# A change to a kernel

A Trainium2 kernel in raw Bass. Each change is traced through the code before it is run; then its result is given, and at the end why.

## The inputs

From the reference program:

~~~python
kernel_name = 'mk_gnn_ffn_d1_gnn_r8_0d0028'
~~~

The reference program's inputs, by name, type and shape:

~~~text
x: float32 [1250, 512]
src: int32 [20000]
dst: int32 [20000]
L0_gnn_W_l: float32 [512, 512]
L0_gnn_b_l: float32 [512]
L0_gnn_W_r: float32 [512, 512]
L0_gnn_gamma: float32 [512]
L0_gnn_beta: float32 [512]
L0_ffn_gate_w: float32 [4, 512]
L0_ffn_gate_b: float32 [4]
L0_ffn_ln1_w: float32 [4, 512]
L0_ffn_ln1_b: float32 [4, 512]
L0_ffn_in_proj_w: float32 [4, 1536, 512]
L0_ffn_in_proj_b: float32 [4, 1536]
L0_ffn_out_proj_w: float32 [4, 512, 512]
L0_ffn_out_proj_b: float32 [4, 512]
L0_ffn_ln2_w: float32 [4, 512]
L0_ffn_ln2_b: float32 [4, 512]
L0_ffn_mlp_w1: float32 [4, 256, 512]
L0_ffn_mlp_b1: float32 [4, 256]
L0_ffn_mlp_w2: float32 [4, 512, 256]
L0_ffn_mlp_b2: float32 [4, 512]
~~~

## The kernel

This version passes the check below. Parts that the changes do not touch are left out, as marked.

~~~python
from contextlib import ExitStack
import concourse.bass as bass
from concourse import mybir
F32 = mybir.dt.float32
F16 = mybir.dt.float16
I32 = mybir.dt.int32
ALU = mybir.AluOpType
ACT = mybir.ActivationFunctionType
AX = mybir.AxisListType
N = 1250
D = 512
P = 128
TT = 125
NT = N // TT
NB = 5
BW = N // NB
KC = D // P
E_EDGES = 20000
NCH = E_EDGES // TT
G = 8
NG = NCH // G
GS = 5
GH = G // 2
EPS = 1e-5
NE = 4
LB = 256
LW = NB * LB
DS = D + 2
BIG = 32768.0
LIST = 1536
H = 8
HD = D // H
HID = 256
NTL = LW // P
W_QKV = 0
W_OUT = KC * 3 * D
W_1 = W_OUT + KC * D
W_2 = W_1 + KC * HID
WCOLS = W_2 + HID // P * D
WP = 1024
WB = 5
NWP = WCOLS // WP
QKV_P, OUT_P, W1_P = (W_OUT - W_QKV) // WP, W_1 // WP, W_2 // WP
L1W, L1B, BQ, BK, BV, L2W, L2B, B1 = 0, 4, 8, 12, 16, 20, 24, 28
NPAR = 30
MARK = HD
SHIFT = 96
NPB = 4
FAR = -30000.0
class Tally:
    def __init__(self, engine, name, start=0):
        self.engine = engine
        self.reg = engine.alloc_register(name)
        engine.reg_mov(self.reg, start)
        self.off = 0
    def at(self, k):
        return self.engine.snap(self.reg) + (self.off + k)
    def skip(self, n):
        self.off += n
    def settle(self):
        if self.off:
            self.engine.reg_add(self.reg, self.reg, self.off)
        self.off = 0
def spans_of(nb):
    return [(c0, min(512, nb * LB - c0)) for c0 in range(0, nb * LB, 512)]
def scores_beside(nx, i):
    first = nx // 6 if nx > 4 else nx // 4
    return [k for k in (2 * (i - first), 2 * (i - first) + 1) if 0 <= k < nx]
def row_beside(nx):
    return min(nx - 1, nx // 6 + nx // 2 + 3)
def settle(self):
        if self.off:
            self.engine.reg_add(self.reg, self.reg, self.off)
        self.off = 0
def settle(tallies):
    for t in tallies:
        t.settle()
def program(nc, x, src, dst, gnn_w, gnn_par, gate_w, gate_b, ew, epar_d, erow, out):
    stack = ExitStack()
    with stack:
        def sem(name):
            return stack.enter_context(nc.semaphore(name))
        def sb(name, shape, dt, where=None):
            return (where or stack).enter_context(nc.sbuf_tensor(name, shape, dt))
        def dram(name, shape, dt):
            return nc.dram_tensor(name, shape, dt, kind="Internal").ap()
        marks_dram = dram("marks_dram", (NE, 2, 2, LW), F16)
        es = dram("es", (NE * LIST, D), F32)
        x2_dram = dram("x2_dram", (N, D), F32)
        lists = dram("lists", (NE * LIST, DS), F32)
        ident = sb("ident", [P, P], F32)
        nblocks = sb("nblocks", [1, NE], I32)
        slots = sb("slots", [TT, NT, 2], I32)
        probs = sb("probs", [TT, NT, 2], F32)
        x2_mem = sb("x2_mem", [P, NTL * DS], F32)
        x2 = x2_mem[0:TT, 0:NT * D].rearrange("p (t d) -> p t d", t=NT)
        w_raw = x2_mem[:, 0:2 * KC * D]
        banks = [stack.enter_context(nc.psum_tensor(f"bank{i}", [P, 512], F32)) for i in range(8)]
# ... lines 99 to 112 left out
        iota = sb("iota", [TT, N], F16, gnn)
# ... lines 114 to 145 left out
        q_hi = sb("q_hi", [P, 2, LW], F16)
        k_hi = sb("k_hi", [P, 2, LW], F16)
        v_head = sb("v_head", [P, 2, NTL, P], F32)
        zero_row = sb("zero_row", [P, D], F32)
        l2half = sb("l2half", [P, NTL], F32)
        route = ExitStack()
        rows = sb("rows", [TT, NT, DS], F32, route)
# ... lines 153 to 166 left out
        gap = sb("gap", [TT, 4, NT], F32, route)
        tri = sb("tri", [TT, TT], F16, route)
        ones_r = sb("ones_r", [TT, P], F16, route)
        before = sb("before", [TT, 2, NE, NT], F32, route)
        tile_sum = sb("tile_sum", [P, 2, NE, NT], F32, route)
        tile_base = sb("tile_base", [P, 2, NE, NT + 1], F32, route)
# ... lines 173 to 193 left out
        v_stat = x2_mem[:, :].rearrange("p (t d) -> p t d", t=NTL)
        v_rows = v_stat[:, :, 0:D]
        probs_t = sb("probs_t", [P, NPB, 512], F32)
        oT = [sb(f"oT{i}", [P, H // 2, LW], F16) for i in range(2)]
        n2 = sb("n2", [P, 2, D], F32)
        t32 = sb("t32", [P, 2, 512], F32)
        halves = sb("halves", [P, 2, 2, LW], F16)
        row_par = sb("row_par", [P, 2, D], F32)
        den = sb("den", [P, LW], F32)
        o_pair = sb("o_pair", [P, LW], F32)
        mx = sb("mx", [P, 2, NTL, 3], F32)
        neg_max = sb("neg_max", [P, 2, NTL], F16)
        l2st = sb("l2st", [P, NTL, 6], F32)
        l2mv = sb("l2mv", [P, NTL, 2], F32)
        l2r = sb("l2r", [P, NTL], F32)
        pp, sbk, stb, pvb = banks[0:2], banks[2:4], banks[4:6], banks[6:8]
        s_x = [sem(f"s_xin{t}") for t in range(NT)]
        s_edges = sem("s_edges")
        s_gw = sem("s_gw")
# ... lines 213 to 254 left out
        s_x2out = sem("s_x2out")
# ... lines 256 to 260 left out
        s_idle = sem("s_idle")
# ... lines 262 to 266 left out
        s_rp = sem("s_rp")
        s_nr = [sem(f"s_nr{b}") for b in range(NB)]
        s_xr = sem("s_xr")
        s_es = [sem(f"s_es{b}") for b in range(NB)]
        s_esz = sem("s_esz")
        s_stored = sem("s_stored")
        s_econst = sem("s_econst")
        s_pp = sem("s_pp")
        s_taken = sem("s_taken")
# ... lines 276 to 287 left out
        s_xb = sem("s_xb")
        s_l2v = sem("s_l2v")
        s_l2r = sem("s_l2r")
        s_n1 = sem("s_n1")
        s_n2 = sem("s_n2")
        s_fin = sem("s_fin")
        s_g = [sem(f"s_g{i}") for i in range(2)]
        s_xy = [sem(f"s_xy{i}") for i in range(2)]
        s_y = sem("s_y")
        s_yout = [sem(f"s_yout{i}") for i in range(2)]
        s_gate = sem("s_gate")
        s_rmv = sem("s_rmv")
        s_rr = sem("s_rr")
# ... lines 301 to 317 left out
        s_logit = sem("s_logit")
        w_r = w_raw.rearrange("p (m c n) -> p m c n", m=2, c=KC)
        x_t = x.rearrange("(t p) d -> p t d", p=TT)
        x2d_t = x2_dram.rearrange("(t p) d -> p t d", p=TT)
        b_at = [banks[6], banks[7]]
        ab = [banks[0:3], banks[3:6]]
        A_COLS = [(0, 512), (512, 512), (1024, N - 1024)]
        AT_COLS = [(0, 4), (4, 4), (8, 2)]
        block = stack.enter_context(nc.Block())
        @block.sync
        def _(sp):
            def load_piece(e, p):
                if isinstance(e, int):
                    if p >= WB:
                        sp.wait_ge(s_elo, p - WB + 1)
                    rows_of_e = ew[e:e + 1, :, :]
                else:
                    rows_of_e = ew[bass.ds(nc.s_assert_within(e, 0, NE - 1), 1), :, :]
                    sp.wait_ge(s_elo, e * NWP + (p - WB + 1))
                sp.dma_start(w_stage[:, p % WB, :], rows_of_e[:, :, p * WP:(p + 1) * WP].rearrange(
                    "a p n -> (a p) n")).then_inc(s_wst[p % WB], 16)
# ... lines 339 to 347 left out
                sp.dma_start(x_again[:, t % 2, :], x_t[:, t, :]).then_inc(s_xagain[t % 2], 16)
            for t in range(NT):
                sp.wait_ge(s_x2, t + 1)
                sp.dma_start(x2d_t[:, t, :], x2[:, t, :]).then_inc(s_x2out, 16)
            sp.dma_start(gate[:, :], gate_w.partition_broadcast(TT)).then_inc(s_gate, 16)
            sp.dma_start(gate_bias[:, :], gate_b.partition_broadcast(TT)).then_inc(s_gate, 16)
            for p in range(QKV_P):
                load_piece(0, p)
            sp.wait_ge(s_marks, 1)
            sp.dma_start(marks_dram, marks[:, :, :, :]).then_inc(s_marksout, 16)
            sp.wait_ge(s_x2out, 16 * NT)
            sp.wait_ge(s_marksout, 16)
            sp.wait_ge(s_scat, 16 * (2 * NT + 2 * NE))
            sp.sem_inc(s_routed, 1)
            taken = Tally(sp, "sp_taken", 2)
            stored = [Tally(sp, f"sp_stored{b}", 16) for b in range(NB)]
            for b in range(NB):
                sp.sem_inc(s_es[b], 16)
            sp.dma_start(epar[:, :, :], epar_d).then_inc(s_epar, 16)
            sp.wait_ge(s_nblocks, 1)
            sp.wait_ge(s_econst, 9)
            def expert_sp(e, nb):
                for b in range(nb):
                    list_rows = lists[bass.ds(e * LIST + b * LB, LB), :].rearrange("(t p) d -> p t d", p=P)
                    sp.wait_ge(s_es[b], stored[b].at(0))
                    sp.sem_inc(s_idle, 1)
                    sp.dma_start(v_stat[:, 2 * b:2 * b + 2, :],
                                 list_rows).then_inc(s_nr[b], 16)
                for side, m in enumerate((q_hi, k_hi)):
                    for hd in range(2):
                        sp.dma_start(m[MARK:MARK + 2, hd, :], marks_dram[bass.ds(e, 1), side, :, :].rearrange(
                            "a r n -> (a r) n")).then_inc(s_mk, 16)
                sp.dma_start(row_par[:, :, :], erow[bass.ds(e, 1), :, :].partition_broadcast(P)).then_inc(s_rp, 16)
                for p in range(QKV_P, NWP):
                    load_piece(e, p)
                with sp.If(e < NE - 1):
                    for p in range(WB):
                        load_piece(e + 1, p)
                sp.dma_start(es[bass.ds(e * LIST + nb * LB, LIST - nb * LB), :].rearrange("(i p) d -> p i d", p=P),
                             zero_row[:, :].unsqueeze(1).broadcast_to([P, (LIST - nb * LB) // P, D])
                             ).then_inc(s_esz, 16)
                list_rows = lists[bass.ds(e * LIST, nb * LB), 0:D].rearrange("(t p) d -> p t d", p=P)
                sp.wait_ge(s_vh, e * H + H)
                sp.sem_inc(s_idle, 1)
                sp.dma_start(v_rows[:, 0:2 * nb, :], list_rows).then_inc(s_xr, 16)
                with sp.If(e < NE - 1):
                    for p in range(WB, QKV_P):
                        load_piece(e + 1, p)
                nt, ns = 2 * nb, len(spans_of(nb))
                taken.skip(4 * nt + 2 * H * ns + 2 * ns)
                for b in range(nb):
                    es_rows = es[bass.ds(e * LIST + b * LB, LB), :].rearrange("(t p) d -> p t d", p=P)
                    sp.wait_ge(s_taken, taken.at(2 * b + 2))
                    sp.sem_inc(s_idle, 1)
                    sp.dma_start(es_rows, v_rows[:, 2 * b:2 * b + 2, :]).then_inc(s_es[b], 16)
                    stored[b].skip(16)
                taken.skip(nt)
                for r in [taken] + stored:
                    r.settle()
            with sp.Fori(0, NE) as e:
                sp.wait_ge(s_fin, e + 1)
                nb_e = sp.value_load(nblocks[0:1, bass.ds(e, 1)], min_val=1, max_val=NB)
                for nb in range(1, NB + 1):
                    with sp.If(nb_e == nb):
                        expert_sp(e, nb)
            for b in range(NB):
                sp.wait_ge(s_es[b], stored[b].at(0))
                sp.sem_inc(s_idle, 1)
            sp.wait_ge(s_esz, 16 * NE)
            sp.sem_inc(s_stored, 1)
            def x2_again(t):
                sp.dma_start(t32[0:TT, t % 2, :], x2d_t[:, t, :]).then_inc(s_xy[t % 2], 16)
            x2_again(0)
            x2_again(1)
            for t in range(NT):
                sp.wait_ge(s_y, t + 1)
                sp.dma_start(out.rearrange("(t p) d -> p t d", p=TT)[:, t, :], n2[0:TT, t % 2, :]
                             ).then_inc(s_yout[t % 2], 16)
                if t + 2 < NT:
                    x2_again(t + 2)
            for i in range(2):
                sp.wait_ge(s_yout[i], 16 * (NT // 2))
        @block.gpsimd
        def _(pool):
            def low_weights(e, p):
                cols = slice(p * WP, (p + 1) * WP)
                pool.wait_ge(s_ehi, e * NWP + (p + 1))
                nc.gpsimd.tensor_tensor(w16[:, 1, cols], w_stage[:, p % WB, :], w16[:, 0, cols],
                                        ALU.subtract).then_inc(s_elo, 1)
            nc.gpsimd.memset(ident[:, :], 0.0).then_inc(s_pch, 1)
            nc.gpsimd.memset(half[:, :], -0.5).then_inc(s_pch, 1)
# ... lines 439 to 486 left out
            nc.gpsimd.iota(list0[:, :, :], pattern=[[LIST, NE], [0, NT]], base=0, channel_multiplier=0,
                           allow_small_or_imprecise_dtypes=True).then_inc(s_tri, 1)
            nc.gpsimd.iota(pad_iota[:, :, :], pattern=[[LIST, NE], [P, 2]], base=0, channel_multiplier=1,
                           allow_small_or_imprecise_dtypes=True).then_inc(s_tri, 1)
            nc.gpsimd.iota(pos[:, :], pattern=[[1, LW]], base=0, channel_multiplier=0,
                           allow_small_or_imprecise_dtypes=True).then_inc(s_tri, 1)
            pool.wait_ge(s_rpch, 2)
            nc.gpsimd.affine_select(out=tri[:, :], in_=tri[:, :], compare_op=ALU.is_gt, fill=0.0,
                                    base=0, pattern=[[1, TT]], channel_multiplier=-1).then_inc(s_tri, 1)
            pool.wait_ge(s_rmv, 1)
            nc.gpsimd.tensor_tensor(rrstd[:, :], rmv[:, :, 1], minus_half[:, :], ALU.pow).then_inc(s_rr, 1)
            nc.gpsimd.memset(zeros[:, :], 0.0).then_inc(s_zero, 1)
            pool.wait_ge(s_rmv, 2)
            nc.gpsimd.tensor_tensor(rows[:, :, D + 1], rmv[:, :, 1], minus_half[:, :], ALU.pow).then_inc(s_rr, 1)
            for p in range(QKV_P):
                low_weights(0, p)
            nc.gpsimd.tensor_copy(ident_h[:, :], ident[:, :]).then_inc(s_econst, 1)
            nc.gpsimd.memset(q_hi[:, :, :], 0.0).then_inc(s_econst, 1)
            nc.gpsimd.memset(k_hi[:, :, :], 0.0).then_inc(s_econst, 1)
            nc.gpsimd.memset(v_head[:, :, :, :], 1.0).then_inc(s_econst, 1)
            nc.gpsimd.memset(l2half[:, :], -0.5).then_inc(s_econst, 1)
            nc.gpsimd.memset(zero_row[:, :], 0.0).then_inc(s_econst, 1)
            pool.wait_ge(s_econst, 6)
            nc.gpsimd.memset(k_hi[SHIFT:SHIFT + 1, :, :], 1.0).then_inc(s_econst, 3)
            pool.wait_ge(s_econst, 9)
            pool.wait_ge(s_slots, 1)
            pool.wait_ge(s_rn, 1)
            pool.wait_ge(s_rr, 2)
            for t in range(NT):
                for k in range(2):
                    nc.gpsimd.indirect_dma_start(
                        out=lists, out_offset=bass.IndirectOffsetOnAxis(ap=slots[:, t, k:k + 1], axis=0),
                        in_=rows[:, t, :], in_offset=None, bounds_check=NE * LIST - 1,
                        oob_is_err=False).then_inc(s_scat, 16)
            pool.wait_ge(s_zero, 1)
            pool.wait_ge(s_pads, 1)
            for e in range(NE):
                for i in range(2):
                    nc.gpsimd.indirect_dma_start(
                        out=lists, out_offset=bass.IndirectOffsetOnAxis(ap=pad_row[:, e, i:i + 1], axis=0),
                        in_=zeros[:, :], in_offset=None, bounds_check=NE * LIST - 1,
                        oob_is_err=False).then_inc(s_scat, 16)
            pool.wait_ge(s_routed, 1)
            taken = Tally(pool, "pool_taken", 2)
            summed = Tally(pool, "pool_summed", 4)
            normed = Tally(pool, "pool_normed", 0)
            def expert_pool(e, nb):
                spans, nt = spans_of(nb), 2 * nb
                ns = len(spans)
                taken.skip(2 * nt)
                pool.wait_ge(s_taken, taken.at(0))
                taken.settle()
                def copy_values(j, hd):
                    nc.gpsimd.tensor_copy(v_head[:, hd, 0:nt, hd * HD:(hd + 1) * HD],
                                          v_rows[:, 0:nt, bass.ds(j * P + hd * HD, HD)]).then_inc(s_vh, 1)
                def after_head():
                    summed.skip(ns * nt)
                    pool.wait_ge(s_pv, summed.at(0))
                    pool.sem_inc(s_idle, 1)
                for hd in range(2):
                    nc.gpsimd.tensor_copy(v_head[:, hd, 0:nt, hd * HD:(hd + 1) * HD], v_rows[:, 0:nt, hd * HD:(hd + 1) * HD]
                                          ).then_inc(s_vh, 1)
                for p in range(QKV_P, NWP):
                    low_weights(e, p)
                summed.settle()
                with nc.gpsimd.Fori(0, H // 2 - 1) as j:
                    after_head()
                    copy_values(j + 1, 0)
                    after_head()
                    copy_values(j + 1, 1)
                    summed.settle()
                summed.skip(2 * ns * nt)
                pool.wait_ge(s_xr, e * 16 + 16)
                pool.wait_ge(s_rp, e * 16 + 16)
                for t in range(nt):
                    nc.gpsimd.tensor_tensor(v_rows[:, t, :], v_rows[:, t, :], row_par[:, 0, :],
                                            ALU.add).then_inc(s_xb, 1)
                with nc.gpsimd.If(e < NE - 1):
                    for p in range(QKV_P // 2):
                        low_weights(e + 1, p)
                pool.wait_ge(s_l2v, e + 1)
                nc.gpsimd.tensor_tensor(l2r[:, 0:nt], l2mv[:, 0:nt, 1], l2half[:, 0:nt], ALU.pow).then_inc(s_l2r, 1)
                with nc.gpsimd.If(e < NE - 1):
                    for p in range(QKV_P // 2, QKV_P):
                        low_weights(e + 1, p)
                for t in range(nt):
                    pool.wait_ge(s_n2, normed.at(t + 1))
                    nc.gpsimd.tensor_tensor(v_rows[:, t, :], v_rows[:, t, :], row_par[:, 1, :],
                                            ALU.add).then_inc(s_xb, 1)
                normed.skip(nt)
                taken.skip(8 * ns * 2 + 3 * nt + 2 * ns)
                for r in (taken, normed, summed):
                    r.settle()
            with nc.gpsimd.Fori(0, NE) as e:
                nb_e = nc.gpsimd.value_load(nblocks[0:1, bass.ds(e, 1)], min_val=1, max_val=NB)
                for nb in range(1, NB + 1):
                    with nc.gpsimd.If(nb_e == nb):
                        expert_pool(e, nb)
            pool.wait_ge(s_stored, 1)
            for t in range(NT):
                if t >= 2:
                    pool.wait_ge(s_y, t - 1)
                for k in range(2):
                    nc.gpsimd.indirect_dma_start(
                        out=probs_t[0:TT, 2 * (t % 2) + k, :], out_offset=None, in_=es,
                        in_offset=bass.IndirectOffsetOnAxis(ap=slots[:, t, k:k + 1], axis=0),
                        bounds_check=NE * LIST - 1, oob_is_err=False).then_inc(s_g[t % 2], 16)
        @block.scalar
        def _(act):
            def high_weights(e, p):
                act.wait_ge(s_wst[p % WB], e * (16 * NWP // WB) + 16 * (p // WB + 1))
                nc.scalar.copy(w16[:, 0, p * WP:(p + 1) * WP], w_stage[:, p % WB, :]).then_inc(s_ehi, 1)
# ... lines 599 to 611 left out
            def copy_rows(t, u):
                act.wait_ge(s_arow, t + 1)
                for k, (c0, cn) in enumerate(A_COLS):
                    last = nc.scalar.copy(a_row[:, u, c0:c0 + cn], ab[u][k][0:TT, 0:cn])
                last.then_inc(s_acopy, 1)
# ... lines 617 to 702 left out
                def copy_maxima(hd):
                    for s, (c0, cn) in enumerate(spans):
                        act.wait_ge(s_pp, filled.at(s + 1))
                        nc.scalar.copy(q_hi[SHIFT:SHIFT + 1, hd, c0:c0 + cn],
                                       pp[(hd * ns + s) % 2][0:1, 0:cn]).then_inc(s_taken, 1)
                    filled.skip(ns)
# ... lines 709 to 772 left out
        def _(pe):
# ... lines 774 to 888 left out
            PASSES = [(0, 0), (1, 0), (0, 1)]
            def product(bank, lhs, rhs, chunks):
                for n, (a, b) in enumerate(PASSES):
                    for c in range(chunks):
                        last = nc.tensor.matmul(bank, lhs(a, c), rhs(b, c), start=(n == 0 and c == 0),
                                                stop=(n == 2 and c == chunks - 1))
                return last
            def turn(rows_of, t):
                for c in range(KC):
                    last = nc.tensor.transpose(pp[t % 2][:, c * P:(c + 1) * P], rows_of[:, c * P:(c + 1) * P],
                                               ident[:, :])
                last.then_inc(s_pp, 1)
# ... lines 901 to 1057 left out
        def _(dve):
            chain = [0]
            def link(ins):
                chain[0] += 1
                ins.then_inc(s_dch, 1)
                dve.wait_ge(s_dch, chain[0])
# ... lines 1064 to 1157 left out
            for t in range(NT):
# ... lines 1159 to 1162 left out
                nc.vector.tensor_tensor(x2[:, t, :], banks[2 + t % 2][0:TT, :], x_again[:, t % 2, :],
                                        ALU.add).then_inc(s_x2, 1)
            def row_stats(src_rows, stage):
                for t in range(NT):
                    last = nc.vector.bn_stats(rst6[:, t, :], src_rows(t)).then_inc(s_rst, 1)
                for t in range(NT):
                    dve.wait_ge(s_rst, stage * NT + t + 1)
                    last = nc.vector.bn_aggr(rmv[:, t, :], rst6[:, t, :])
                link(last)
                nc.vector.tensor_scalar(rmv[:, :, 1], rmv[:, :, 1], EPS, None, ALU.add).then_inc(s_rmv, 1)
                dve.wait_ge(s_rr, stage + 1)
            dve.wait_ge(s_x2, NT)
            row_stats(lambda t: x2[:, t, :], 0)
            for t in range(NT):
                nc.vector.tensor_scalar(rows[:, t, 0:D], x2[:, t, :], rmv[:, t, 0:1], rrstd[:, t:t + 1],
                                        ALU.subtract, ALU.mult).then_inc(s_xf, 1)
            dve.wait_ge(s_xf, NT)
            row_stats(lambda t: rows[:, t, 0:D], 1)
            nc.vector.tensor_copy(rows[:, :, D], rmv[:, :, 0]).then_inc(s_rn, 1)
            dve.wait_ge(s_gate, 32)
            for t in range(NT):
# ... lines 1184 to 1214 left out
            link(last)
            nc.vector.tensor_tensor(gap[:, 0, :], best[:, 1, :], best[:, 0, :], ALU.subtract).then_inc(s_gap, 1)
            dve.wait_ge(s_ex, 1)
            link(nc.vector.tensor_scalar(gap[:, 2, :], gap[:, 1, :], 1.0, None, ALU.add))
            link(nc.vector.reciprocal(gap[:, 3, :], gap[:, 2, :]))
            nc.vector.tensor_copy(probs[:, :, 0], gap[:, 3, :])
            nc.vector.tensor_tensor(probs[:, :, 1], gap[:, 1, :], gap[:, 3, :], ALU.mult)
            dve.wait_ge(s_pref, 1)
            dve.wait_ge(s_tot, 1)
            nc.vector.tensor_copy(before[:, :, :, :].rearrange("p k e t -> p (k e t)"),
# ... lines 1225 to 1241 left out
            link(last)
            nc.vector.tensor_copy(slots[:, :, :].rearrange("p t k -> p k t"), slot_f[:, :, :]).then_inc(s_slots, 1)
            link(nc.vector.tensor_tensor(total[:, :], tile_base[:, 0, :, NT], tile_base[:, 1, :, NT], ALU.add))
            link(nc.vector.tensor_tensor(pad_f[:, :, :], pad_iota[:, :, :],
                                         total[:, :].unsqueeze(2).broadcast_to([P, NE, 2]), ALU.add))
            nc.vector.tensor_copy(pad_row[:, :, :], pad_f[:, :, :]).then_inc(s_pads, 1)
            link(nc.vector.memset(blocks_f[:, 0, :], 1.0))
            for b in range(1, NB):
                link(nc.vector.tensor_scalar(blocks_f[:, 1, :], total[0:1, :], float(b * LB), None, ALU.is_gt))
                link(nc.vector.tensor_tensor(blocks_f[:, 0, :], blocks_f[:, 0, :], blocks_f[:, 1, :], ALU.add))
            nc.vector.tensor_copy(nblocks[:, :], blocks_f[:, 0, :]).then_inc(s_nblocks, 1)
            dve.wait_ge(s_rr, 2)
            nc.vector.tensor_tensor(own[:, 0, :], tile_base[0:NE, 0, :, NT], ident[0:NE, 0:NE], ALU.mult)
            link(nc.vector.tensor_tensor(own[:, 1, :], total[0:NE, :], ident[0:NE, 0:NE], ALU.mult))
            link(nc.vector.tensor_reduce(bound[:, :], own[:, :, :], AX.X, ALU.add))
# ... lines 1257 to 1260 left out
            nc.vector.tensor_scalar(marks[:, 1, :, :], in_grp[:, :, :], BIG, -BIG, ALU.mult,
                                    ALU.add).then_inc(s_marks, 1)
            dve.wait_ge(s_nblocks, 1)
            dve.wait_ge(s_routed, 1)
            dve.wait_ge(s_epar, 16)
            dve.wait_ge(s_econst, 9)
            dve.sem_inc(s_split, 2)
            dve.sem_inc(s_mx, 2)
            dve.sem_inc(s_oT, 1)
            dve.sem_inc(s_fin, 1)
            filled = Tally(dve, "dve_ppfilled", 0)
            taken = Tally(dve, "dve_taken", 2)
            seconds = Tally(dve, "dve_seconds", 0)
            steps = Tally(dve, "dve_steps", 0)
# ... lines 1275 to 1281 left out
            def step(ins):
                ins.then_inc(s_ech, 1)
                steps.skip(1)
                dve.wait_ge(s_ech, steps.at(0))
            def split_columns(t, count_at):
                dve.wait_ge(s_taken, taken.at(count_at))
                cols = slice(t * P, (t + 1) * P)
                src_t = t32[:, t % 2, :].rearrange("p (c n) -> p c n", c=KC)
                step(nc.vector.tensor_copy(hT[0][:, :, cols], src_t))
                nc.vector.tensor_tensor(hT[1][:, :, cols], src_t, hT[0][:, :, cols],
                                        ALU.subtract).then_inc(s_split, 1)
            def expert_dve(e, nb):
                spans, nt = spans_of(nb), 2 * nb
                ns = len(spans)
                nx = ns * nt
                for t in range(nt + 2):
                    if t < nt:
                        if t % 2 == 0:
                            dve.wait_ge(s_nr[t // 2], loaded[t // 2].at(16))
                            loaded[t // 2].skip(16)
                        nc.vector.tensor_scalar(v_rows[:, t, :], v_rows[:, t, :], v_stat[:, t, D:D + 1],
                                                v_stat[:, t, D + 1:D + 2], ALU.subtract, ALU.mult).then_inc(s_n1, 1)
                    if t >= 2:
                        split_columns(t - 2, t - 1)
                splits.skip(nt)
                taken.skip(2 * nt)
                filled.skip(2 * nt)
                for r in counts:
# ... lines 1310 to 1375 left out
                def finish(j):
                    divide(j, ns - 1)
                    on.skip(2 * ns)
                    heads.skip(ns)
# ... lines 1380 to 1409 left out
                filled.skip(2 * H * ns)
                seconds.skip(1)
                dve.wait_ge(s_oT, heads.at(0))
                for t in range(nt):
                    dve.wait_ge(s_xb, biased.at(t + 1))
                    dve.wait_ge(s_pp, filled.at(t + 1))
                    nc.vector.tensor_tensor(v_rows[:, t, :], pp[t % 2][:, :], v_rows[:, t, :],
                                            ALU.add).then_inc(s_taken, 1)
                    if t > 0:
                        dve.wait_ge(s_taken, taken.at(t))
                        nc.vector.bn_stats(l2st[:, t - 1, :], v_rows[:, t - 1, :])
                dve.wait_ge(s_taken, taken.at(nt))
                step(nc.vector.bn_stats(l2st[:, nt - 1, :], v_rows[:, nt - 1, :]))
                dve.sem_inc(s_idle, 1)
# ... lines 1424 to 1441 left out
                for k in range(2 * ns):
                    hc, (c0, cn) = k // ns, spans[k % ns]
                    dve.wait_ge(s_taken, taken.at(k + 1))
                    step(nc.vector.tensor_copy(hid[0][:, hc, c0:c0 + cn], t32[:, k % 2, 0:cn]))
                    nc.vector.tensor_tensor(hid[1][:, hc, c0:c0 + cn], t32[:, k % 2, 0:cn],
                                            hid[0][:, hc, c0:c0 + cn], ALU.subtract).then_inc(s_split, 1)
                taken.skip(2 * ns)
                filled.skip(2 * ns)
                for t in range(nt):
                    dve.wait_ge(s_xb, biased.at(t + 1))
                    dve.wait_ge(s_pp, filled.at(t + 1))
                    last = nc.vector.tensor_tensor(v_rows[:, t, :], pp[t % 2][:, :], v_rows[:, t, :],
                                                   ALU.add).then_inc(s_taken, 1)
                biased.skip(nt)
                taken.skip(nt)
                filled.skip(nt)
                dve.wait_ge(s_taken, taken.at(0))
                dve.sem_inc(s_fin, 1)
                splits.skip(nt + 2 * ns)
                for r in counts:
                    r.settle()
            splits = Tally(dve, "dve_splits", 2)
            loaded = [Tally(dve, f"dve_loaded{b}", 0) for b in range(NB)]
            counts += [splits] + loaded
            with nc.vector.Fori(0, NE) as e:
                nb_e = nc.vector.value_load(nblocks[0:1, bass.ds(e, 1)], min_val=1, max_val=NB)
                step(nc.vector.tensor_copy(ep[:, :].unsqueeze(1), epar[:, bass.ds(e, 1), :]))
                nc.vector.tensor_scalar(ep[:, BQ:BK], ep[:, BQ:BK], HD ** -0.5, None, ALU.mult).then_inc(s_ep, 1)
                steps.settle()
                for nb in range(1, NB + 1):
                    with nc.vector.If(nb_e == nb):
                        expert_dve(e, nb)
            for t in range(NT):
                dve.wait_ge(s_xy[t % 2], 16 * (t // 2 + 1))
                dve.wait_ge(s_g[t % 2], 32 * (t // 2 + 1))
                if t >= 2:
                    dve.wait_ge(s_yout[t % 2], 16 * (t // 2))
                y = n2[0:TT, t % 2, :]
                step(nc.vector.scalar_tensor_tensor(y, probs_t[0:TT, 2 * (t % 2), :], probs[:, t, 0:1],
                                                    t32[0:TT, t % 2, :], ALU.mult, ALU.add))
                nc.vector.scalar_tensor_tensor(y, probs_t[0:TT, 2 * (t % 2) + 1, :], probs[:, t, 1:2], y,
                                               ALU.mult, ALU.add).then_inc(s_y, 1)
_INS = ['x', 'src', 'dst', 'gnn_w', 'gnn_par', 'gate_w', 'gate_b', 'ew', 'epar', 'erow']
_OUTS = [((N, D), 'float32')]
def kernel(**inputs):
    import numpy as _np
    import concourse.bacc as _bacc
    from concourse import mybir as _mybir
    from concourse.bass_utils import run_bass_kernel_spmd as _run
    def chunked(v):
        return v.reshape(-1, P).T
    def by_chunk(w):
        w = w.transpose(0, 2, 1)
        return w.reshape(NE, -1, P, w.shape[2]).transpose(0, 2, 1, 3).reshape(NE, P, -1)
    a = {k: _np.asarray(v) for k, v in inputs.items()}
    lay = {
        'x': a['x'],
        'src': a['src'].reshape(NCH, TT).T,
        'dst': a['dst'].reshape(NCH, TT).T,
        'gnn_w': _np.concatenate([a[k].T.reshape(KC, P, D).transpose(1, 0, 2).reshape(P, KC * D)
                                  for k in ('L0_gnn_W_l', 'L0_gnn_W_r')], 1),
        'gnn_par': _np.stack([chunked(a[k]) for k in ('L0_gnn_b_l', 'L0_gnn_gamma', 'L0_gnn_beta')], 1),
        'gate_w': a['L0_ffn_gate_w'],
        'gate_b': a['L0_ffn_gate_b'].reshape(1, NE),
        'ew': _np.concatenate([by_chunk(a['L0_ffn_' + k]) for k in ('in_proj_w', 'out_proj_w', 'mlp_w1', 'mlp_w2')], 2),
        'epar': _np.concatenate([a['L0_ffn_' + k].reshape(NE, -1, P).transpose(2, 0, 1) for k in (
            'ln1_w', 'ln1_b', 'in_proj_b', 'ln2_w', 'ln2_b', 'mlp_b1')], 2),
        'erow': _np.stack([a['L0_ffn_out_proj_b'], a['L0_ffn_mlp_b2']], 1),
    }
    nc = _bacc.Bacc("TRN2", target_bir_lowering=False, num_devices=1)
    arrays, args = {}, []
    for name in _INS:
        v = _np.ascontiguousarray(lay[name])
        arrays[f"in_{name}_dram"] = v
        args.append(nc.dram_tensor(f"in_{name}_dram", v.shape, _mybir.dt.from_np(v.dtype), kind="ExternalInput").ap())
    for i, (shape, dtype) in enumerate(_OUTS):
        dt = _mybir.dt.from_np(_np.dtype(dtype))
        args.append(nc.dram_tensor(f"out_{i}_dram", shape, dt, kind="ExternalOutput").ap())
    program(nc, *args)
    r = _run(nc, [arrays], core_ids=[0])
    return r.results[0]["out_0_dram"]
~~~

## The check

Each version is built for the chip and then run in the instruction-level simulator with its race detector on. The run must end, and the outputs must be finite and agree with the reference within bounds. A version can fail by a data race, a semaphore race, a deadlock, NaN or inf, wrong values, a read of memory that it has not written, or a refusal by the build. The simulator fills memory that was never written with NaN and refuses most reads of bytes that still belong to an earlier tile.

## Change 1, to the kernel above

~~~diff
--- before.py
+++ after.py
@@ -25,7 +25,8 @@
 NE = 4
 LB = 256
 LW = NB * LB
-DS = D + 2
+DS = D + 5
+NOT_A_ROW = 4096.0
 BIG = 32768.0
 LIST = 1536
 H = 8
@@ -85,13 +86,11 @@
         def dram(name, shape, dt):
             return nc.dram_tensor(name, shape, dt, kind="Internal").ap()
         marks_dram = dram("marks_dram", (NE, 2, 2, LW), F16)
-        es = dram("es", (NE * LIST, D), F32)
-        x2_dram = dram("x2_dram", (N, D), F32)
         lists = dram("lists", (NE * LIST, DS), F32)
         ident = sb("ident", [P, P], F32)
         nblocks = sb("nblocks", [1, NE], I32)
         slots = sb("slots", [TT, NT, 2], I32)
-        probs = sb("probs", [TT, NT, 2], F32)
+        first_n = sb("first_n", [P, NE], F32)
         x2_mem = sb("x2_mem", [P, NTL * DS], F32)
         x2 = x2_mem[0:TT, 0:NT * D].rearrange("p (t d) -> p t d", t=NT)
         w_raw = x2_mem[:, 0:2 * KC * D]
@@ -146,7 +145,6 @@
         q_hi = sb("q_hi", [P, 2, LW], F16)
         k_hi = sb("k_hi", [P, 2, LW], F16)
         v_head = sb("v_head", [P, 2, NTL, P], F32)
-        zero_row = sb("zero_row", [P, D], F32)
         l2half = sb("l2half", [P, NTL], F32)
         route = ExitStack()
         rows = sb("rows", [TT, NT, DS], F32, route)
@@ -197,15 +195,21 @@
         oT = [sb(f"oT{i}", [P, H // 2, LW], F16) for i in range(2)]
         n2 = sb("n2", [P, 2, D], F32)
         t32 = sb("t32", [P, 2, 512], F32)
-        halves = sb("halves", [P, 2, 2, LW], F16)
         row_par = sb("row_par", [P, 2, D], F32)
-        den = sb("den", [P, LW], F32)
-        o_pair = sb("o_pair", [P, LW], F32)
         mx = sb("mx", [P, 2, NTL, 3], F32)
         neg_max = sb("neg_max", [P, 2, NTL], F16)
         l2st = sb("l2st", [P, NTL, 6], F32)
         l2mv = sb("l2mv", [P, NTL, 2], F32)
         l2r = sb("l2r", [P, NTL], F32)
+        place = sb("place", [P, NTL], F32)
+        share = sb("share", [P, 3, NTL], F32)
+        token = sb("token", [P, NTL], I32)
+        attention = ExitStack()
+        halves = sb("halves", [P, 2, 2, LW], F16, attention)
+        den = sb("den", [P, LW], F32, attention)
+        o_pair = sb("o_pair", [P, LW], F32, attention)
+        attention.close()
+        total_rows = sb("total_rows", [P, NTL, D], F32)
         pp, sbk, stb, pvb = banks[0:2], banks[2:4], banks[4:6], banks[6:8]
         s_x = [sem(f"s_xin{t}") for t in range(NT)]
         s_edges = sem("s_edges")
@@ -267,9 +271,14 @@
         s_rp = sem("s_rp")
         s_nr = [sem(f"s_nr{b}") for b in range(NB)]
         s_xr = sem("s_xr")
-        s_es = [sem(f"s_es{b}") for b in range(NB)]
-        s_esz = sem("s_esz")
-        s_stored = sem("s_stored")
+        s_probs = sem("s_probs")
+        s_first = sem("s_first")
+        s_given = sem("s_given")
+        s_attended = sem("s_attended")
+        s_token = sem("s_token")
+        s_share = sem("s_share")
+        s_run = sem("s_run")
+        s_back_out = sem("s_back_out")
         s_econst = sem("s_econst")
         s_pp = sem("s_pp")
         s_taken = sem("s_taken")
@@ -291,10 +300,7 @@
         s_n1 = sem("s_n1")
         s_n2 = sem("s_n2")
         s_fin = sem("s_fin")
-        s_g = [sem(f"s_g{i}") for i in range(2)]
-        s_xy = [sem(f"s_xy{i}") for i in range(2)]
         s_y = sem("s_y")
-        s_yout = [sem(f"s_yout{i}") for i in range(2)]
         s_gate = sem("s_gate")
         s_rmv = sem("s_rmv")
         s_rr = sem("s_rr")
@@ -318,7 +324,7 @@
         s_logit = sem("s_logit")
         w_r = w_raw.rearrange("p (m c n) -> p m c n", m=2, c=KC)
         x_t = x.rearrange("(t p) d -> p t d", p=TT)
-        x2d_t = x2_dram.rearrange("(t p) d -> p t d", p=TT)
+        out_t = out.rearrange("(t p) d -> p t d", p=TT)
         b_at = [banks[6], banks[7]]
         ab = [banks[0:3], banks[3:6]]
         A_COLS = [(0, 512), (512, 512), (1024, N - 1024)]
@@ -348,7 +354,7 @@
                 sp.dma_start(x_again[:, t % 2, :], x_t[:, t, :]).then_inc(s_xagain[t % 2], 16)
             for t in range(NT):
                 sp.wait_ge(s_x2, t + 1)
-                sp.dma_start(x2d_t[:, t, :], x2[:, t, :]).then_inc(s_x2out, 16)
+                sp.dma_start(out_t[:, t, :], x2[:, t, :]).then_inc(s_x2out, 16)
             sp.dma_start(gate[:, :], gate_w.partition_broadcast(TT)).then_inc(s_gate, 16)
             sp.dma_start(gate_bias[:, :], gate_b.partition_broadcast(TT)).then_inc(s_gate, 16)
             for p in range(QKV_P):
@@ -359,18 +365,12 @@
             sp.wait_ge(s_marksout, 16)
             sp.wait_ge(s_scat, 16 * (2 * NT + 2 * NE))
             sp.sem_inc(s_routed, 1)
-            taken = Tally(sp, "sp_taken", 2)
-            stored = [Tally(sp, f"sp_stored{b}", 16) for b in range(NB)]
-            for b in range(NB):
-                sp.sem_inc(s_es[b], 16)
             sp.dma_start(epar[:, :, :], epar_d).then_inc(s_epar, 16)
             sp.wait_ge(s_nblocks, 1)
             sp.wait_ge(s_econst, 9)
             def expert_sp(e, nb):
                 for b in range(nb):
                     list_rows = lists[bass.ds(e * LIST + b * LB, LB), :].rearrange("(t p) d -> p t d", p=P)
-                    sp.wait_ge(s_es[b], stored[b].at(0))
-                    sp.sem_inc(s_idle, 1)
                     sp.dma_start(v_stat[:, 2 * b:2 * b + 2, :],
                                  list_rows).then_inc(s_nr[b], 16)
                 for side, m in enumerate((q_hi, k_hi)):
@@ -383,9 +383,6 @@
                 with sp.If(e < NE - 1):
                     for p in range(WB):
                         load_piece(e + 1, p)
-                sp.dma_start(es[bass.ds(e * LIST + nb * LB, LIST - nb * LB), :].rearrange("(i p) d -> p i d", p=P),
-                             zero_row[:, :].unsqueeze(1).broadcast_to([P, (LIST - nb * LB) // P, D])
-                             ).then_inc(s_esz, 16)
                 list_rows = lists[bass.ds(e * LIST, nb * LB), 0:D].rearrange("(t p) d -> p t d", p=P)
                 sp.wait_ge(s_vh, e * H + H)
                 sp.sem_inc(s_idle, 1)
@@ -393,40 +390,12 @@
                 with sp.If(e < NE - 1):
                     for p in range(WB, QKV_P):
                         load_piece(e + 1, p)
-                nt, ns = 2 * nb, len(spans_of(nb))
-                taken.skip(4 * nt + 2 * H * ns + 2 * ns)
-                for b in range(nb):
-                    es_rows = es[bass.ds(e * LIST + b * LB, LB), :].rearrange("(t p) d -> p t d", p=P)
-                    sp.wait_ge(s_taken, taken.at(2 * b + 2))
-                    sp.sem_inc(s_idle, 1)
-                    sp.dma_start(es_rows, v_rows[:, 2 * b:2 * b + 2, :]).then_inc(s_es[b], 16)
-                    stored[b].skip(16)
-                taken.skip(nt)
-                for r in [taken] + stored:
-                    r.settle()
             with sp.Fori(0, NE) as e:
                 sp.wait_ge(s_fin, e + 1)
                 nb_e = sp.value_load(nblocks[0:1, bass.ds(e, 1)], min_val=1, max_val=NB)
                 for nb in range(1, NB + 1):
                     with sp.If(nb_e == nb):
                         expert_sp(e, nb)
-            for b in range(NB):
-                sp.wait_ge(s_es[b], stored[b].at(0))
-                sp.sem_inc(s_idle, 1)
-            sp.wait_ge(s_esz, 16 * NE)
-            sp.sem_inc(s_stored, 1)
-            def x2_again(t):
-                sp.dma_start(t32[0:TT, t % 2, :], x2d_t[:, t, :]).then_inc(s_xy[t % 2], 16)
-            x2_again(0)
-            x2_again(1)
-            for t in range(NT):
-                sp.wait_ge(s_y, t + 1)
-                sp.dma_start(out.rearrange("(t p) d -> p t d", p=TT)[:, t, :], n2[0:TT, t % 2, :]
-                             ).then_inc(s_yout[t % 2], 16)
-                if t + 2 < NT:
-                    x2_again(t + 2)
-            for i in range(2):
-                sp.wait_ge(s_yout[i], 16 * (NT // 2))
         @block.gpsimd
         def _(pool):
             def low_weights(e, p):
@@ -496,6 +465,8 @@
             pool.wait_ge(s_rmv, 1)
             nc.gpsimd.tensor_tensor(rrstd[:, :], rmv[:, :, 1], minus_half[:, :], ALU.pow).then_inc(s_rr, 1)
             nc.gpsimd.memset(zeros[:, :], 0.0).then_inc(s_zero, 1)
+            nc.gpsimd.iota(rows[:, :, D + 4], pattern=[[TT, NT]], base=-int(NOT_A_ROW), channel_multiplier=1,
+                           allow_small_or_imprecise_dtypes=True).then_inc(s_rr, 1)
             pool.wait_ge(s_rmv, 2)
             nc.gpsimd.tensor_tensor(rows[:, :, D + 1], rmv[:, :, 1], minus_half[:, :], ALU.pow).then_inc(s_rr, 1)
             for p in range(QKV_P):
@@ -505,13 +476,15 @@
             nc.gpsimd.memset(k_hi[:, :, :], 0.0).then_inc(s_econst, 1)
             nc.gpsimd.memset(v_head[:, :, :, :], 1.0).then_inc(s_econst, 1)
             nc.gpsimd.memset(l2half[:, :], -0.5).then_inc(s_econst, 1)
-            nc.gpsimd.memset(zero_row[:, :], 0.0).then_inc(s_econst, 1)
+            nc.gpsimd.iota(place[:, :], pattern=[[P, NTL]], base=0, channel_multiplier=1,
+                           allow_small_or_imprecise_dtypes=True).then_inc(s_econst, 1)
             pool.wait_ge(s_econst, 6)
             nc.gpsimd.memset(k_hi[SHIFT:SHIFT + 1, :, :], 1.0).then_inc(s_econst, 3)
             pool.wait_ge(s_econst, 9)
             pool.wait_ge(s_slots, 1)
             pool.wait_ge(s_rn, 1)
-            pool.wait_ge(s_rr, 2)
+            pool.wait_ge(s_rr, 3)
+            pool.wait_ge(s_probs, 2)
             for t in range(NT):
                 for k in range(2):
                     nc.gpsimd.indirect_dma_start(
@@ -530,6 +503,9 @@
             taken = Tally(pool, "pool_taken", 2)
             summed = Tally(pool, "pool_summed", 4)
             normed = Tally(pool, "pool_normed", 0)
+            gathered = Tally(pool, "pool_gathered", 0)
+            added = Tally(pool, "pool_added", 0)
+            pool.wait_ge(s_x2out, 16 * NT)
             def expert_pool(e, nb):
                 spans, nt = spans_of(nb), 2 * nb
                 ns = len(spans)
@@ -566,31 +542,41 @@
                         low_weights(e + 1, p)
                 pool.wait_ge(s_l2v, e + 1)
                 nc.gpsimd.tensor_tensor(l2r[:, 0:nt], l2mv[:, 0:nt, 1], l2half[:, 0:nt], ALU.pow).then_inc(s_l2r, 1)
-                with nc.gpsimd.If(e < NE - 1):
-                    for p in range(QKV_P // 2, QKV_P):
-                        low_weights(e + 1, p)
+                pool.wait_ge(s_attended, e + 1)
+                pool.wait_ge(s_token, e + 1)
+                pool.sem_inc(s_idle, 1)
+                for t in range(nt):
+                    nc.gpsimd.indirect_dma_start(
+                        out=total_rows[:, t, :], out_offset=None, in_=out,
+                        in_offset=bass.IndirectOffsetOnAxis(ap=token[:, t:t + 1], axis=0),
+                        bounds_check=N - 1, oob_is_err=False).then_inc(s_run, 16)
                 for t in range(nt):
                     pool.wait_ge(s_n2, normed.at(t + 1))
                     nc.gpsimd.tensor_tensor(v_rows[:, t, :], v_rows[:, t, :], row_par[:, 1, :],
                                             ALU.add).then_inc(s_xb, 1)
+                with nc.gpsimd.If(e < NE - 1):
+                    for p in range(QKV_P // 2, QKV_P):
+                        low_weights(e + 1, p)
                 normed.skip(nt)
                 taken.skip(8 * ns * 2 + 3 * nt + 2 * ns)
-                for r in (taken, normed, summed):
+                for t in range(nt):
+                    pool.wait_ge(s_y, added.at(t + 1))
+                    pool.sem_inc(s_idle, 1)
+                    nc.gpsimd.indirect_dma_start(
+                        out=out, out_offset=bass.IndirectOffsetOnAxis(ap=token[:, t:t + 1], axis=0),
+                        in_=total_rows[:, t, :], in_offset=None, bounds_check=N - 1,
+                        oob_is_err=False).then_inc(s_back_out, 16)
+                added.skip(nt)
+                gathered.skip(16 * nt)
+                pool.wait_ge(s_back_out, gathered.at(0))
+                pool.sem_inc(s_given, 1)
+                for r in (taken, normed, summed, added, gathered):
                     r.settle()
             with nc.gpsimd.Fori(0, NE) as e:
                 nb_e = nc.gpsimd.value_load(nblocks[0:1, bass.ds(e, 1)], min_val=1, max_val=NB)
                 for nb in range(1, NB + 1):
                     with nc.gpsimd.If(nb_e == nb):
                         expert_pool(e, nb)
-            pool.wait_ge(s_stored, 1)
-            for t in range(NT):
-                if t >= 2:
-                    pool.wait_ge(s_y, t - 1)
-                for k in range(2):
-                    nc.gpsimd.indirect_dma_start(
-                        out=probs_t[0:TT, 2 * (t % 2) + k, :], out_offset=None, in_=es,
-                        in_offset=bass.IndirectOffsetOnAxis(ap=slots[:, t, k:k + 1], axis=0),
-                        bounds_check=NE * LIST - 1, oob_is_err=False).then_inc(s_g[t % 2], 16)
         @block.scalar
         def _(act):
             def high_weights(e, p):
@@ -1170,7 +1156,7 @@
                     last = nc.vector.bn_aggr(rmv[:, t, :], rst6[:, t, :])
                 link(last)
                 nc.vector.tensor_scalar(rmv[:, :, 1], rmv[:, :, 1], EPS, None, ALU.add).then_inc(s_rmv, 1)
-                dve.wait_ge(s_rr, stage + 1)
+                dve.wait_ge(s_rr, stage * 2 + 1)
             dve.wait_ge(s_x2, NT)
             row_stats(lambda t: x2[:, t, :], 0)
             for t in range(NT):
@@ -1217,8 +1203,8 @@
             dve.wait_ge(s_ex, 1)
             link(nc.vector.tensor_scalar(gap[:, 2, :], gap[:, 1, :], 1.0, None, ALU.add))
             link(nc.vector.reciprocal(gap[:, 3, :], gap[:, 2, :]))
-            nc.vector.tensor_copy(probs[:, :, 0], gap[:, 3, :])
-            nc.vector.tensor_tensor(probs[:, :, 1], gap[:, 1, :], gap[:, 3, :], ALU.mult)
+            nc.vector.tensor_copy(rows[:, :, D + 2], gap[:, 3, :]).then_inc(s_probs, 1)
+            nc.vector.tensor_tensor(rows[:, :, D + 3], gap[:, 1, :], gap[:, 3, :], ALU.mult).then_inc(s_probs, 1)
             dve.wait_ge(s_pref, 1)
             dve.wait_ge(s_tot, 1)
             nc.vector.tensor_copy(before[:, :, :, :].rearrange("p k e t -> p (k e t)"),
@@ -1245,12 +1231,13 @@
             link(nc.vector.tensor_tensor(pad_f[:, :, :], pad_iota[:, :, :],
                                          total[:, :].unsqueeze(2).broadcast_to([P, NE, 2]), ALU.add))
             nc.vector.tensor_copy(pad_row[:, :, :], pad_f[:, :, :]).then_inc(s_pads, 1)
+            nc.vector.tensor_copy(first_n[:, :], tile_base[:, 0, :, NT]).then_inc(s_first, 1)
             link(nc.vector.memset(blocks_f[:, 0, :], 1.0))
             for b in range(1, NB):
                 link(nc.vector.tensor_scalar(blocks_f[:, 1, :], total[0:1, :], float(b * LB), None, ALU.is_gt))
                 link(nc.vector.tensor_tensor(blocks_f[:, 0, :], blocks_f[:, 0, :], blocks_f[:, 1, :], ALU.add))
             nc.vector.tensor_copy(nblocks[:, :], blocks_f[:, 0, :]).then_inc(s_nblocks, 1)
-            dve.wait_ge(s_rr, 2)
+            dve.wait_ge(s_rr, 3)
             nc.vector.tensor_tensor(own[:, 0, :], tile_base[0:NE, 0, :, NT], ident[0:NE, 0:NE], ALU.mult)
             link(nc.vector.tensor_tensor(own[:, 1, :], total[0:NE, :], ident[0:NE, 0:NE], ALU.mult))
             link(nc.vector.tensor_reduce(bound[:, :], own[:, :, :], AX.X, ALU.add))
@@ -1268,6 +1255,7 @@
             dve.sem_inc(s_mx, 2)
             dve.sem_inc(s_oT, 1)
             dve.sem_inc(s_fin, 1)
+            dve.sem_inc(s_given, 1)
             filled = Tally(dve, "dve_ppfilled", 0)
             taken = Tally(dve, "dve_taken", 2)
             seconds = Tally(dve, "dve_seconds", 0)
@@ -1290,6 +1278,16 @@
                 step(nc.vector.tensor_copy(hT[0][:, :, cols], src_t))
                 nc.vector.tensor_tensor(hT[1][:, :, cols], src_t, hT[0][:, :, cols],
                                         ALU.subtract).then_inc(s_split, 1)
+            def owners(e, nt):
+                dve.wait_ge(s_given, e + 1)
+                w0, w1, mix = share[:, 0, 0:nt], share[:, 1, 0:nt], share[:, 2, 0:nt]
+                nc.vector.tensor_scalar(token[:, 0:nt], v_stat[:, 0:nt, D + 4], NOT_A_ROW, None,
+                                        ALU.add).then_inc(s_token, 1)
+                nc.vector.tensor_copy(w0, v_stat[:, 0:nt, D + 2])
+                nc.vector.tensor_tensor(w1, v_stat[:, 0:nt, D + 3], v_stat[:, 0:nt, D + 2], ALU.subtract)
+                step(nc.vector.tensor_scalar(mix, place[:, 0:nt], first_n[:, bass.ds(e, 1)], None, ALU.is_ge))
+                step(nc.vector.tensor_tensor(mix, mix, w1, ALU.mult))
+                nc.vector.tensor_tensor(mix, mix, w0, ALU.add).then_inc(s_share, 1)
             def expert_dve(e, nb):
                 spans, nt = spans_of(nb), 2 * nb
                 ns = len(spans)
@@ -1303,6 +1301,7 @@
                                                 v_stat[:, t, D + 1:D + 2], ALU.subtract, ALU.mult).then_inc(s_n1, 1)
                     if t >= 2:
                         split_columns(t - 2, t - 1)
+                owners(e, nt)
                 splits.skip(nt)
                 taken.skip(2 * nt)
                 filled.skip(2 * nt)
@@ -1410,6 +1409,7 @@
                 filled.skip(2 * H * ns)
                 seconds.skip(1)
                 dve.wait_ge(s_oT, heads.at(0))
+                dve.sem_inc(s_attended, 1)
                 for t in range(nt):
                     dve.wait_ge(s_xb, biased.at(t + 1))
                     dve.wait_ge(s_pp, filled.at(t + 1))
@@ -1447,22 +1447,35 @@
                                             hid[0][:, hc, c0:c0 + cn], ALU.subtract).then_inc(s_split, 1)
                 taken.skip(2 * ns)
                 filled.skip(2 * ns)
-                for t in range(nt):
-                    dve.wait_ge(s_xb, biased.at(t + 1))
-                    dve.wait_ge(s_pp, filled.at(t + 1))
-                    last = nc.vector.tensor_tensor(v_rows[:, t, :], pp[t % 2][:, :], v_rows[:, t, :],
-                                                   ALU.add).then_inc(s_taken, 1)
+                dve.wait_ge(s_share, e + 1)
+                dve.wait_ge(s_run, fetched.at(16 * nt))
+                dve.sem_inc(s_idle, 1)
+                for t in range(nt + 1):
+                    if t < nt:
+                        dve.wait_ge(s_xb, biased.at(t + 1))
+                        dve.wait_ge(s_pp, filled.at(t + 1))
+                        nc.vector.tensor_tensor(v_rows[:, t, :], pp[t % 2][:, :], v_rows[:, t, :],
+                                                ALU.add).then_inc(s_taken, 1)
+                    if t > 0:
+                        dve.wait_ge(s_taken, taken.at(t))
+                        nc.vector.scalar_tensor_tensor(total_rows[:, t - 1, :], v_rows[:, t - 1, :],
+                                                       share[:, 2, t - 1:t], total_rows[:, t - 1, :],
+                                                       ALU.mult, ALU.add).then_inc(s_y, 1)
                 biased.skip(nt)
                 taken.skip(nt)
                 filled.skip(nt)
-                dve.wait_ge(s_taken, taken.at(0))
+                fetched.skip(16 * nt)
+                results.skip(nt)
+                dve.wait_ge(s_y, results.at(0))
                 dve.sem_inc(s_fin, 1)
                 splits.skip(nt + 2 * ns)
                 for r in counts:
                     r.settle()
             splits = Tally(dve, "dve_splits", 2)
             loaded = [Tally(dve, f"dve_loaded{b}", 0) for b in range(NB)]
-            counts += [splits] + loaded
+            fetched = Tally(dve, "dve_fetched", 0)
+            results = Tally(dve, "dve_results", 0)
+            counts += [splits, fetched, results] + loaded
             with nc.vector.Fori(0, NE) as e:
                 nb_e = nc.vector.value_load(nblocks[0:1, bass.ds(e, 1)], min_val=1, max_val=NB)
                 step(nc.vector.tensor_copy(ep[:, :].unsqueeze(1), epar[:, bass.ds(e, 1), :]))
@@ -1471,16 +1484,6 @@
                 for nb in range(1, NB + 1):
                     with nc.vector.If(nb_e == nb):
                         expert_dve(e, nb)
-            for t in range(NT):
-                dve.wait_ge(s_xy[t % 2], 16 * (t // 2 + 1))
-                dve.wait_ge(s_g[t % 2], 32 * (t // 2 + 1))
-                if t >= 2:
-                    dve.wait_ge(s_yout[t % 2], 16 * (t // 2))
-                y = n2[0:TT, t % 2, :]
-                step(nc.vector.scalar_tensor_tensor(y, probs_t[0:TT, 2 * (t % 2), :], probs[:, t, 0:1],
-                                                    t32[0:TT, t % 2, :], ALU.mult, ALU.add))
-                nc.vector.scalar_tensor_tensor(y, probs_t[0:TT, 2 * (t % 2) + 1, :], probs[:, t, 1:2], y,
-                                               ALU.mult, ALU.add).then_inc(s_y, 1)
 _INS = ['x', 'src', 'dst', 'gnn_w', 'gnn_par', 'gate_w', 'gate_b', 'ew', 'epar', 'erow']
 _OUTS = [((N, D), 'float32')]
 def kernel(**inputs):
~~~

### Trace

1. Hunks in order.
 - Constants: `DS` goes 514 to 517, plus `NOT_A_ROW`. This touches `rows`, `lists`, `v_stat` and `zeros`.
 - Storage: `es`, `x2_dram`, `probs` and `zero_row` go. `first_n`, `place`, `share` and `token` come, and `total_rows` lies over `halves`, `den` and `o_pair`.
 - Semaphores: the `s_es`, `s_esz`, `s_stored`, `s_g`, `s_xy` and `s_yout` families go. Eight semaphores come.
 - SP: x2 goes to `out`; the `es` stores and the final output stage go.
 - Pool: two iotas, more waits, a gather from `out`, a scatter to `out`, and half of `low_weights` moved later.
 - DVE: `s_rr` counts, probabilities into `rows`, `first_n`, `owners`, `s_attended`, and a weighted add into `total_rows`. The final combine goes.

2. Do the row sizes hold? `x2_mem` has 10 * 517 = 5170 floats. `x2` needs 5120 and `w_raw` 4096, so both views fit. `x2_mem` and `rows` grow by 120 bytes each, while `zero_row` frees 2048 and `probs` 80. The new small tensors cost 16 + 40 + 120 + 40 bytes. `total_rows` is 10 * 512 * 4 = 20480 bytes. `halves` is 10240, `den` 5120 and `o_pair` 5120, together also 20480. The listed sizes shrink overall.

3. Is every column of `rows` written before the scatter? D is covered by `s_rn`. D+1 and D+4 are covered by `s_rr` 3, and D+2 and D+3 by `s_probs` 2. `s_rr` counts rrstd as 1, the iota as 2 and the second pow as 3. The DVE waits are stage 0 -> 1 and stage 1 -> 3. The three increments come from one engine in its order, and the late DVE wait was raised to 3. Column D+4 holds p + 125 t - 4096, so adding 4096 returns the row 0..1249 exactly in fp32.

4. What do padding rows give? `zeros` holds 0 in D+4, so token = 4096 > N-1 = 1249, and both indirect DMAs skip the row. Padding reaches 256 rows past the total, at most 1250 + 256 = 1506 < 1536, so `lists` is filled to the end of every loaded block.

5. Is the weight the right one? First choices occupy positions 0..first_n-1 and second choices follow, and `total` is the sum of the two `tile_base` ends. `place >= first_n` gives 1 for a second choice, and mix = w0 + 1 * (w1 - w0) = w1. Otherwise it is w0. The weights 1/(1+g) and g/(1+g) match the removed `probs`.

6. Same-engine order in `owners`: the copy to w0 and the subtract to w1 have no own wait, but the following `step` waits on a later DVE instruction before w1 is read. ScalarE/VectorE queues are strict FIFO in the Trainium skill's PSUM page, and the printed `own` pair uses the same form. `first_n` is followed by many `link` waits. `first_n[:, bass.ds(e, 1)]` is a [P, 1] fp32 pointer scalar at a register-held offset. The Trainium skill does not say such an offset is barred.

7. Is `out` ordered? x2 stores: Pool waits `s_x2out` 160 before any expert, the full count of ten DMAs. Expert 0's gathers count 16 nt on `s_run`. DVE waits for all of it, adds, and raises `s_y`. Pool scatters tile t after `added.at(t + 1)`, then waits 16 nt on `s_back_out` before expert 1 can gather. With nb = 3, nt = 6: 96 gathered, s_y 1..6, 96 scattered; expert 1 ends at 192 and 12 if it also has nb = 3. Each token is in one expert's list once, so valid indices are unique within a DMA.

8. `token` reuse: DVE rewrites it for e only after `s_given` >= e + 1. The initial increment gives e = 0, and Pool's increment after its `s_back_out` wait gives the rest. Pool reads it after `s_token` e + 1. Closed both ways.

9. Can the moved `low_weights` deadlock? QKV_P = 6, so pieces 0..2 stay early and 3..5 move behind the norm adds. SP's piece 5 waits only for piece 0's low part. The moved pieces use stages 3, 4 and 0. `s_elo` order stays 0..5. The scatter waits on `s_y`, and DVE needs `s_xb`, which now precedes the moved pieces. DVE's `owners(e+1)` waits for Pool's end of e, and that end needs nothing of DVE's e+1. No cycle in the printed lines. `high_weights` calls in expert_act are left out.

10. Is `total_rows` free when gathered into? Pool waits `s_attended`, raised after `heads.at(0)`, when the oT splits are done. The other side: may e+1 write `halves` while e's scatter reads? DVE writes come after `owners`, which waits `s_given`. An ACT write before that would race. `scaled_pair`, `split_pair` and `copy_sums` are left out. The printed partner `split_columns` takes ACT's output through `t32`, but this does not prove the pair form. Left open, moderate.

11. Padding rows of `total_rows` are skipped by the gather, yet DVE reads all 128 partitions. With nb = 3, tile 4 covers bytes 8192..10239, which is `halves[.., 1, 1, 256:1280]`, and only 768 columns are used in that case. Bytes 9216..10239 may then never have been written by attention. Whether an earlier phase wrote them depends on left-out allocations. The affected rows are never stored, since their token is out of bounds, so the output stays finite. A NaN on the way is possible, not shown.

12. `place` is allocated after the route buffers, while Pool writes it with the early constants, before `s_slots`. `l2half` is allocated before `route`. Does `place` fall on a live route buffer? Printed tensors before it after `v_stat` add up to 16384 + 20480 + 3 * 4096 + 240 + 40 + 240 + 80 + 40 + 120 (`share` follows, so drop the 120) = 49792 bytes. `rows` takes 20680 of route; other route tensors and the place of `hT` and `hid` are left out. If those two lie between, `place` sits roughly 30 KiB deeper. An overlap would be a race with DVE routing writes. Open, and the printed lines do not establish it.

13. Removed waits: SP's reload of `v_stat` for e+1 rested on `s_es`. It now rests on `s_fin`, raised after `s_y` shows the last read of `v_rows`. Pool's adds are seen by DVE through `s_xb`. The `s_econst` total stays 6 then 9, as the `place` iota replaces the `zero_row` memset.

14. Weighing: counts, tokens, weights and DRAM order close. The riskiest new access is the gather into `total_rows` over the attention buffers, closed by `s_attended` before and `s_given` after for DVE's writers. The `place` overlap and the unwritten padding bytes stay as possible faults that no printed line proves. The forecast is a pass with clear reservations, a data race being the likeliest failure.

Verdict before the run: it passes the check (chance of passing: 54 in 100).

### Result

The version passed the check. It also gave the right result on a Trainium2 chip.

## Why change 1 passed

A near version failed with a data race:

~~~text
RaceCondition: Single-core race (core 0)
WRITE(token) without proper synchronization with prior op READ(token) that updates s_back_out to 16, but this WRITE only waited on s_back_out >= 0.
Prior Instruction I-1602 :  PL DMACopy out=[dt.float32@out_0_dram_set:[[512, 1250], [1, 512]]] in=[dt.float32@total_rows_set:[[5120, 128], [1, 512]], dt.int32@token_set:[[10, 128], [1, 1]], R[Pool_val_1249_1600]] queue=qPoolDynamic mode=Copy oob_is_err=False cce_op=AluOpType.bypass single_packet=False ant_dge_precooked=False  update:S[s_back_out]+=16
[cut]
~~~

From that version to this one (the hunks that bear on the fault; 2 others are left out):

~~~diff
--- before.py
+++ after.py
@@ -274,4 +274,5 @@
         s_probs = sem("s_probs")
         s_first = sem("s_first")
+        s_given = sem("s_given")
         s_attended = sem("s_attended")
         s_token = sem("s_token")
@@ -567,4 +570,5 @@
                 gathered.skip(16 * nt)
                 pool.wait_ge(s_back_out, gathered.at(0))
+                pool.sem_inc(s_given, 1)
                 for r in (taken, normed, summed, added, gathered):
                     r.settle()
@@ -1252,4 +1256,5 @@
             dve.sem_inc(s_oT, 1)
             dve.sem_inc(s_fin, 1)
+            dve.sem_inc(s_given, 1)
             filled = Tally(dve, "dve_ppfilled", 0)
             taken = Tally(dve, "dve_taken", 2)
@@ -1275,4 +1280,5 @@
                                         ALU.subtract).then_inc(s_split, 1)
             def owners(e, nt):
+                dve.wait_ge(s_given, e + 1)
                 w0, w1, mix = share[:, 0, 0:nt], share[:, 1, 0:nt], share[:, 2, 0:nt]
                 nc.vector.tensor_scalar(token[:, 0:nt], v_stat[:, 0:nt, D + 4], NOT_A_ROW, None,
~~~

The easiest break is the reuse of `token` from one expert to the next. Pool scatters tile t to `out` with `token[:, t:t + 1]` as its index source, and that DMA is still reading after it has been issued. DVE, meanwhile, can move on to expert e+1 once `s_y` shows its own adds are done, and `owners` then rewrites `token`.

In the passing version Pool waits `s_back_out` at `gathered.at(0)` and only then does `pool.sem_inc(s_given, 1)`. `owners` opens with `dve.wait_ge(s_given, e + 1)`. The initial `dve.sem_inc(s_given, 1)` lets expert 0 through, and each finished expert admits the next.

The near version lacks these lines. Its message names the pair: the READ(token) by DMA I-1602, which updates `s_back_out` to 16, against a WRITE(token) that "only waited on s_back_out >= 0". That the write is the `tensor_scalar` in `owners` follows from the code.

The deciding rule is in the message, and the Trainium skill's DMA page agrees: only the full completion count shows that a DMA has finished. The DRAM order through `out` rests on the same full wait before the next expert's gathers. The padding rows stay harmless because token 4096 exceeds `N - 1`.

The trace in hindsight. Step 8 decided it: it closed `token` reuse both ways through `s_given`, the very pair that raced in the near version. Step 7 closed the DRAM order with the right counts.

Step 12 is false. Its sum begins with "16384", but `probs_t` is 4 * 512 * 4 = 8192 bytes. The total is therefore 41600 and not "49792", and the excess over `rows` is 20920 bytes.

Step 10 (ACT writes to `halves`) and step 12 (`place` over route buffers) rested on left-out lines. The pass settles both for the simulator's run, as no race was reported. Step 11's possible NaN did not fail the check.

To carry over. When a per-expert index tensor feeds indirect DMAs, check that the next expert's write of it waits for the full completion count of the last DMA that reads it, not just for the compute that preceded that DMA.
